# Per-unit split of the y accumulation between engines, chosen separately for the first batch and the later ones

A Trainium2 kernel in raw Bass, reviewed for correctness before it was run.

## The reference

~~~python
import numpy as np
import jax
import jax.numpy as jnp
def _softmax(x, axis=-1):
    return jax.nn.softmax(x, axis=axis)
def _gelu(x):
    return jax.nn.gelu(x, approximate=True)
def _silu(x):
    return jax.nn.silu(x)
def _sigmoid(x):
    return jax.nn.sigmoid(x)
def _layernorm(x, axis=-1, eps=1e-05):
    m = jnp.mean(x, axis=axis, keepdims=True)
    v = jnp.var(x, axis=axis, keepdims=True)
    return (x - m) / jnp.sqrt(v + eps)
def _scatter_add(tgt, idx, src, axis=0):
    return tgt.at[idx].add(src)
def _segment_sum(src, seg, n):
    return jax.ops.segment_sum(src, seg, n)
kernel_name = 'mk_recurrent_d1_jaxref_r8_84aeb4'
def setup_inputs(seed: int=0):
    np.random.seed(seed)
    _w = jnp.asarray
    def _L0_attn_setup():
        import jax, jax.numpy as jnp
        import numpy as np
        H = 512
        D = 1024
        N = 16
        K = 4
        R = 32
        BATCH = 1
        L = 256
        EPS = 1e-06
        def _rmsnorm(x, w):
            return x * jax.lax.rsqrt(jnp.mean(x * x, axis=-1, keepdims=True) + EPS) * w
        key = jax.random.key(seed)
        ks = jax.random.split(key, 10)
        s = 0.02
        return {'hidden_states': jax.random.normal(ks[0], (BATCH, L, H), jnp.float32), 'W_in': jax.random.normal(ks[1], (2 * D, H), jnp.float32) * s, 'conv_w': jax.random.normal(ks[2], (D, K), jnp.float32) * s, 'conv_b': jax.random.normal(ks[3], (D,), jnp.float32) * s, 'Wx': jax.random.normal(ks[4], (R + 2 * N, D), jnp.float32) * s, 'dt_ln_w': jnp.ones((R,), jnp.float32), 'b_ln_w': jnp.ones((N,), jnp.float32), 'c_ln_w': jnp.ones((N,), jnp.float32), 'Wdt': jax.random.normal(ks[5], (D, R), jnp.float32) * s, 'dt_bias': jax.random.normal(ks[6], (D,), jnp.float32) * s, 'A': -jnp.exp(jax.random.normal(ks[7], (D, N), jnp.float32) * 0.5), 'D_param': jnp.ones((D,), jnp.float32), 'W_out': jax.random.normal(ks[8], (H, D), jnp.float32) * s}
    _L0_attn_in = _L0_attn_setup()
    def _L0_ffn_setup():
        import jax, jax.numpy as jnp
        import numpy as np
        HIDDEN = 512
        INTER = 1376
        key = jax.random.key(seed)
        k0, k1, k2, k3 = jax.random.split(key, 4)
        scale_h = 1.0 / np.sqrt(HIDDEN)
        scale_i = 1.0 / np.sqrt(INTER)
        return {'x': jax.random.normal(k0, (4, 32, HIDDEN), dtype=jnp.float32), 'w_gate': jax.random.normal(k1, (INTER, HIDDEN), dtype=jnp.float32) * scale_h, 'w_up': jax.random.normal(k2, (INTER, HIDDEN), dtype=jnp.float32) * scale_h, 'w_down': jax.random.normal(k3, (HIDDEN, INTER), dtype=jnp.float32) * scale_i}
    _L0_ffn_in = _L0_ffn_setup()
    _d = {'L0_attn_hidden_states': _L0_attn_in['hidden_states'], 'L0_attn_W_in': _L0_attn_in['W_in'], 'L0_attn_conv_w': _L0_attn_in['conv_w'], 'L0_attn_conv_b': _L0_attn_in['conv_b'], 'L0_attn_Wx': _L0_attn_in['Wx'], 'L0_attn_dt_ln_w': _L0_attn_in['dt_ln_w'], 'L0_attn_b_ln_w': _L0_attn_in['b_ln_w'], 'L0_attn_c_ln_w': _L0_attn_in['c_ln_w'], 'L0_attn_Wdt': _L0_attn_in['Wdt'], 'L0_attn_dt_bias': _L0_attn_in['dt_bias'], 'L0_attn_A': _L0_attn_in['A'], 'L0_attn_D_param': _L0_attn_in['D_param'], 'L0_attn_W_out': _L0_attn_in['W_out'], 'L0_ffn_w_gate': _L0_ffn_in['w_gate'], 'L0_ffn_w_up': _L0_ffn_in['w_up'], 'L0_ffn_w_down': _L0_ffn_in['w_down']}
    _x0 = _d['L0_attn_hidden_states']
    _d['L0_attn_hidden_states'] = jax.random.normal(jax.random.fold_in(jax.random.key(seed), 1), (4, 512, 512), dtype=_x0.dtype)
    del _x0
    return _d
def reference(L0_attn_hidden_states, L0_attn_W_in, L0_attn_conv_w, L0_attn_conv_b, L0_attn_Wx, L0_attn_dt_ln_w, L0_attn_b_ln_w, L0_attn_c_ln_w, L0_attn_Wdt, L0_attn_dt_bias, L0_attn_A, L0_attn_D_param, L0_attn_W_out, L0_ffn_w_gate, L0_ffn_w_up, L0_ffn_w_down):
    def _L0_attn_ref(hidden_states, W_in, conv_w, conv_b, Wx, dt_ln_w, b_ln_w, c_ln_w, Wdt, dt_bias, A, D_param, W_out):
        import jax, jax.numpy as jnp
        import numpy as np
        H = 512
        D = 1024
        N = 16
        K = 4
        R = 32
        BATCH = 1
        L = 256
        EPS = 1e-06
        def _rmsnorm(x, w):
            return x * jax.lax.rsqrt(jnp.mean(x * x, axis=-1, keepdims=True) + EPS) * w
        proj = hidden_states @ W_in.T
        u, gate = jnp.split(proj, 2, axis=-1)
        x = jnp.transpose(u, (0, 2, 1))
        x = jax.lax.conv_general_dilated(x, conv_w[:, None, :], window_strides=(1,), padding=[(K - 1, 0)], dimension_numbers=('NCH', 'OIH', 'NCH'), feature_group_count=D)
        u = jax.nn.silu(jnp.transpose(x, (0, 2, 1)) + conv_b)
        ssm_p = u @ Wx.T
        dt, Bm, Cm = jnp.split(ssm_p, [R, R + N], axis=-1)
        dt = _rmsnorm(dt, dt_ln_w)
        Bm = _rmsnorm(Bm, b_ln_w)
        Cm = _rmsnorm(Cm, c_ln_w)
        delta = jax.nn.softplus(dt @ Wdt.T + dt_bias)
        def step(state, xs):
            d_t, B_t, C_t, u_t = xs
            dA = jnp.exp(d_t[..., None] * A)
            state = dA * state + (d_t * u_t)[..., None] * B_t[:, None, :]
            y_t = jnp.einsum('bdn,bn->bd', state, C_t)
            return (state, y_t)
        init = jnp.zeros((hidden_states.shape[0], D, N), hidden_states.dtype)
        xs = (jnp.swapaxes(delta, 0, 1), jnp.swapaxes(Bm, 0, 1), jnp.swapaxes(Cm, 0, 1), jnp.swapaxes(u, 0, 1))
        _, ys = jax.lax.scan(step, init, xs)
        y = jnp.swapaxes(ys, 0, 1) + u * D_param
        y = y * jax.nn.silu(gate)
        return y @ W_out.T
    def _L0_ffn_ref(x, w_gate, w_up, w_down):
        import jax, jax.numpy as jnp
        import numpy as np
        HIDDEN = 512
        INTER = 1376
        gate = jax.nn.silu(jnp.einsum('bsh,ih->bsi', x, w_gate))
        up = jnp.einsum('bsh,ih->bsi', x, w_up)
        return jnp.einsum('bsi,hi->bsh', gate * up, w_down)
    x = L0_attn_hidden_states
    xn = _layernorm(x, axis=-1)
    s = _L0_attn_ref(xn, L0_attn_W_in, L0_attn_conv_w, L0_attn_conv_b, L0_attn_Wx, L0_attn_dt_ln_w, L0_attn_b_ln_w, L0_attn_c_ln_w, L0_attn_Wdt, L0_attn_dt_bias, L0_attn_A, L0_attn_D_param, L0_attn_W_out)
    g = _silu(_L0_ffn_ref(xn, L0_ffn_w_gate, L0_ffn_w_up, L0_ffn_w_down))
    x = x + s * g
    return x
_drawn_inputs = setup_inputs
def setup_inputs(seed=0):
    import zlib
    import numpy as np
    out = dict(_drawn_inputs(seed))
    spreads = {'L0_attn_dt_ln_w': (1.0, 0.2),
     'L0_attn_b_ln_w': (1.0, 0.2),
     'L0_attn_c_ln_w': (1.0, 0.2),
     'L0_attn_D_param': (1.0, 0.2)}
    factors = {}
    for name, (base, spread) in spreads.items():
        noise = np.random.default_rng([zlib.crc32(name.encode()), seed]).standard_normal(out[name].shape)
        drawn = base * np.exp(spread * noise) if base else spread * noise
        out[name] = jnp.asarray(drawn.astype(out[name].dtype))
    for name, factor in factors.items():
        out[name] = (out[name] * factor).astype(out[name].dtype)
    return out
~~~

## The kernel before

This version passed the check below.

Parts that the change does not touch are left out, as marked.

~~~python
import numpy as np
import concourse.bass as bass
from concourse import mybir
from concourse.alu_op_type import AluOpType as ALU
from contextlib import ExitStack
NB, T, H, D, N, R, KC, I = 4, 512, 512, 1024, 16, 32, 4, 1376
P = 128
KH, KD, KI, TC = H // P, D // P, -(-I // P), T // P
HF = 2
JH = KD // HF
UNITS = N * HF
SLOTS = 2 * UNITS
SCANS = UNITS * JH
PAIRS = KD // 2
F = R + 2 * N
G = R + 1
FN = F + 1
LN_EPS, RMS_EPS = 1e-5, 1e-6
Z_MAX = 44.0
W_RING, HI_RING, B_RING, U_RING, H_BANKS = 2, 2, 2, 3, 2
FFN0, GATE1, OUT0, U0, DOWN0, GATE0 = 0, 11, 13, 17, 21, 27
ENTRIES = 29
TAIL_DOWN, TAIL_OUT = 29, 35
FIRST = [U0, U0 + 1, U0 + 2, U0 + 3, GATE0, GATE0 + 1]
RING_FIRST = list(range(OUT0)) + [U0, DOWN0, U0 + 1] + list(range(DOWN0 + 1, GATE0))
RING_MID = list(range(OUT0, U0)) + list(range(DOWN0, GATE0))
LAST = list(range(OUT0, U0)) + 2 * [TAIL_DOWN + d for d in range(6)] + [TAIL_OUT + o for o in range(4)]
N_SPLIT, N_MADE = 19, 15
LEAD = 4
Q_FFN, Q_GATE1, Q_XT = 0, 22, 26
S_OUT = 23
GATE0_AT = (45, 46, 47, 50)
U_AT = (31, 32, 34, 35, 37, 38, 40, 41)
DOWN_AT = {33: (0, range(0, 4)), 36: (0, range(4, 8)), 39: (0, range(8, 11)),
           42: (1, range(0, 4)), 43: (1, range(4, 8)), 44: (1, range(8, 11)),
           51: (2, range(0, 3)), 52: (2, range(3, 6)), 53: (2, range(6, 9)), 54: (2, range(9, 11)),
           55: (3, range(0, 3)), 56: (3, range(3, 6)), 57: (3, range(6, 9)), 58: (3, range(9, 11))}
DOWN_BANK, DOWN_SILU = (1, 1, 0, 1), {43: 0, 48: 1, 57: 2, 62: 3}
UD_AT = {34: 0, 37: 1, 40: 2, 43: 3}
U_BANK, GATE0_BANK = (2, 0), (2, 0, 1, 2)
SSM_AT = {48: (0, 1), 49: (2, 3)}
S_YB1, S_Z1, S_OT, S_YB0, S_SQ, S_DTT, S_Z0 = 1, 5, 32, 36, 52, 53, 54
S_TAIL_DOWN, S_TAIL_OUT = (33, 41), 50
Z0_AT, Z0_BANK = (54, 55, 57, 58), (3, 2, 3, 2)
def shift(first):
    return 0 if first else -LEAD
def split_order(first):
    jobs = [(FFN0 + t, shift(first) + Q_FFN + 2 * t) for t in range(KI)]
    jobs += [(GATE1 + e, shift(first) + Q_GATE1 + 2 * e) for e in range(2)]
    jobs = [(k, q, q + 1) for k, q in jobs]
    jobs += [(U0 + e, U_AT[2 * e], U_AT[2 * e + 1]) for e in range(4)]
    jobs += [(GATE0 + e, GATE0_AT[2 * e], GATE0_AT[2 * e + 1]) for e in range(2)]
    return jobs
ORDINAL = {job[0]: o for o, job in enumerate(split_order(True))}
MADE = [(o, job[0], job[1]) for o, job in enumerate(split_order(True)) if o < N_MADE]
HI_AT = {q + 1: (o, k) for o, k, q in MADE}
LO_AT = {q + 2: (o, k) for o, k, q in MADE}
def handed_over(u, first):
    return () if u in (29, 30) or first and u < FIRST_UNIT else (0, 2) if 11 <= u < 23 else (0,)
FIRST_UNIT = 13
OFF, OFF_ADDS, ON = {}, {}, {}
for first in (True, False):
    OFF[first] = [(u, c) for u in range(UNITS) for c in handed_over(u, first)]
    OFF_ADDS[first] = [(u, c) for u, c in OFF[first] if u % N > 0]
    ON[first] = [(u, c) for u in range(UNITS) for c in range(TC) if (u, c) not in OFF[first]]
def total(acts, b):
    return 0 if isinstance(b, int) and b == 0 else b * len(acts[False]) + len(acts[True]) - len(acts[False])
def done_by(acts, b, u, c):
    return total(acts, b) + len([a for a in acts[isinstance(b, int) and b == 0] if a <= (u, c)])
def done_before(acts, b, u, c):
    return total(acts, b) - len([a for a in acts[False] if a > (u, c)])
def dbu_buffer(s):
    return s % U_RING if s < UNITS - 2 else 1 if s == UNITS - 2 else (s + 2) % U_RING
def dbu_free(s):
    before = max(r for r in range(s - SLOTS, s) if dbu_buffer(r % SLOTS) == dbu_buffer(s))
    return 2 * (before + 1)
def down_done(d):
    return max(q for q, (e, ts) in DOWN_AT.items() if any(3 * e + t // 4 in (2 * d, 2 * d + 1) for t in ts))
def load_order(first, last):
    acts = [(2 * i + 0.5, "row", i) for i in range(UNITS - (B_RING if last else 0))]
    if not last:
        acts += [(S_Z0 + 3.5, "b_rows", 0)]
    used = [(q + 1.5, k) for o, k, q in MADE if first]
    if not first:
        used += [(S_OUT + 2 * e + 3.7, OUT0 + e) for e in range(4)]
    if last:
        used += [(S_TAIL_DOWN[m] + d + 2.7, U0 + 6 * m + d) for m in range(2) for d in range(6)]
        used += [(S_TAIL_OUT + 3.7, U0 + 12), (S_TAIL_OUT + 5.7, U0 + 13)]
    else:
        used += [(down_done(d) + 2.7, DOWN0 + d) for d in range(6)]
    acts += [(t, "used", k) for t, k in used]
    jobs = split_order(first)
    acts += [(jobs[o - 2][2] + 2.7, "cached", o) for o in range(N_MADE if first else 2, N_SPLIT) if not (last and jobs[o][0] >= U0)]
    if not last:
        acts += [(GATE0_AT[1] + 2.7, "cached", 1), (GATE0_AT[3] + 2.7, "cached", 0)]
    after = {("row", 7): "b_half"}
    if not last:
        after["row", 5] = "x"
    else:
        after["row", 25] = "x_last"
    if not first:
        after["used", OUT0] = "xres"
        after["row", 20] = "store"
    return [(what, k, after.get((what, k))) for _, what, k in sorted(acts)]
def build(nc, x, w_ring, w_x, w_dt, conv_w, conv_b, a_par, d_par, ln_w, ident_d, out):
    fp32 = mybir.dt.float32
    fp32r = mybir.dt.float32r
    ACT = mybir.ActivationFunctionType
    AX = mybir.AxisListType
    ctx = ExitStack()
    with ctx:
        def sb(name, shape, dtype=fp32):
            return ctx.enter_context(nc.sbuf_tensor("sb_" + name, shape, dtype))
        def ps(name):
            return ctx.enter_context(nc.psum_tensor(name, [P, T], fp32))
        def sem(name):
            return ctx.enter_context(nc.semaphore(name))
        wx = sb("wx", [P, KD, F])
        wdt = sb("wdt", [G, D])
        cw = sb("cw", [P, KD, KC])
        cb = sb("cb", [P, KD])
        apar = sb("apar", [P, KD, N])
        dpar = sb("dpar", [P, KD])
        lnw = sb("lnw", [P, F])
        ident = sb("ident", [P, P])
        half = sb("half", [P, 3 * TC])
        per = sb("per", [P, 2, 3 * TC])
        eps = sb("eps", [P, 2, 3 * TC])
        ring = sb("ring", [P, W_RING, 2, H])
        w_sp = sb("w_sp", [P, HI_RING, 2, 2, H], fp32r)
        w_hi, w_lo = w_sp[:, :, 0], w_sp[:, :, 1]
        x_hi = sb("x_hi", [P, KH, T], fp32r)
        x_lo = sb("x_lo", [P, KH, T], fp32r)
        un = sb("un", [P, KD, T])
        u = sb("u", [P, KD, T])
        delta = sb("delta", [P, KD, T])
        v = sb("v", [P, KD, T])
        sgate = sb("sgate", [P, KD, T])
        ssm = sb("ssm", [P, TC, F])
        nrm = sb("nrm", [P, TC, FN])
        cs = sb("cs", [P, TC, N])
        dtB = sb("dtB", [G + N, T])
        bb = sb("bb", [P, B_RING, T])
        dBu = sb("dBu", [P, U_RING, 2, T])
        h = sb("h", [P, 2, JH, T])
        yT = sb("yT", [P, TC, D])
        part = sb("part", [P, 2, H])
        cs_act = sb("cs_act", [P, TC, N])
        gT = sb("gT", [P, KH, T])
        xio = sb("xio", [P, TC, H])
        S = sb("S", [P, KI, T])
        stats = sb("stats", [P, TC, 6])
        mv = sb("mv", [P, 3, TC])
        row_sum = sb("row_sum", [P, 2, TC])
        rstd = sb("rstd", [P, 3, TC])
        ms = sb("ms", [P, 3, TC, 3])
        pj = [ps(f"pj{i}") for i in range(4)]
        dA = [ps(f"dA{i}") for i in range(2)]
        hT = [ps(f"hT{i}") for i in range(H_BANKS)]
        cth = v[:, 0:2]
        first_ssm_bank = hT + dA
        first_u_bank = [hT[0]] + pj + pj[:3]
        first_z_bank = hT + pj[2:]
        tail_bank = dA + hT
        w_cache = nc.dram_tensor("w_cache", [N_SPLIT, P, 2, 2, H], fp32, kind="Internal").ap()
        b_dram = [nc.dram_tensor(f"b_rows{q}", [N, T], fp32, kind="Internal").ap() for q in range(HF)]
        const_in = sem("const_in")
        id_in = sem("id_in")
        x0_in = [sem(f"x0_in{t}") for t in range(TC)]
        init_done = sem("init_done")
        half_done = sem("half_done")
        w_in = [sem(f"w_in{r}") for r in range(W_RING)]
        x_in = sem("x_in")
        ln_stat = sem("ln_stat")
        ln_sum = sem("ln_sum")
        ln_mean = sem("ln_mean")
        ln_dev = sem("ln_dev")
        ln_aggr = sem("ln_aggr")
        ln_var = sem("ln_var")
        ln_rstd = sem("ln_rstd")
        xn_done = sem("xn_done")
        xT_ps = sem("xT_ps")
        xh_done = sem("xh_done")
        xT_done = sem("xT_done")
        wc_out = [sem(f"wc_out{r}") for r in range(HI_RING)]
        wl_in = [sem(f"wl_in{r}") for r in range(HI_RING)]
        hi_done = sem("hi_done")
        lo_done = sem("lo_done")
        u_ps = sem("u_ps")
        tap0_done = sem("tap0_done")
        tap_done = sem("tap_done")
        th_done = sem("th_done")
        th1_done = sem("th1_done")
        u_done = sem("u_done")
        ssm_ps = sem("ssm_ps")
        sq_done = sem("sq_done")
        ms_done = sem("ms_done")
        mse_done = sem("mse_done")
        rms_done = sem("rms_done")
        sw_done = sem("sw_done")
        nrm_done = sem("nrm_done")
        dtT_ps = sem("dtT_ps")
        dtT_done = sem("dtT_done")
        cs_done = sem("cs_done")
        b_out = [sem(f"b_out{q}") for q in range(HF)]
        b_in = [sem(f"b_in{r}") for r in range(B_RING)]
        z_ps = sem("z_ps")
        za_done = sem("za_done")
        ze_done = sem("ze_done")
        sp_done = sem("sp_done")
        zd_done = sem("zd_done")
        del_done = sem("del_done")
        v_done = sem("v_done")
        ud_done = sem("ud_done")
        dA_done = sem("dA_done")
        dBu_first = sem("dBu_first")
        dBu_done = sem("dBu_done")
        scan_done = sem("scan_done")
        hT_ps = sem("hT_ps")
        y_done = sem("y_done")
        ev_done = sem("ev_done")
        yp_done = sem("yp_done")
        csa_done = sem("csa_done")
        gt_ps = sem("gt_ps")
        gtt_done = sem("gtt_done")
        sg_done = sem("sg_done")
        fg_ps = sem("fg_ps")
        fu_ps = sem("fu_ps")
        fth_done = sem("fth_done")
        fs_done = sem("fs_done")
        f_done = sem("f_done")
        dn_ps = sem("dn_ps")
        gth_done = sem("gth_done")
        g_done = sem("g_done")
        yb_ps = sem("yb_ps")
        yu_done = sem("yu_done")
        yg_done = sem("yg_done")
        op_ps = sem("op_ps")
        og_done = sem("og_done")
        oT_ps = sem("oT_ps")
        o_done = sem("o_done")
        xr_in = sem("xr_in")
        out_dma = sem("out_dma")
        tail_ps = sem("tail_ps")
        last_ps = sem("last_ps")
        consts = [(cw, conv_w), (cb, conv_b), (wx, w_x), (wdt, w_dt), (apar, a_par), (dpar, d_par)]
        N_INIT = 7
        N_CONST = 16 * (len(consts) + 1)
        def last_one(b):
            return isinstance(b, int) and b == NB - 1
        def place(b, k):
            if isinstance(b, int) and b == 0:
                return len(FIRST) + RING_FIRST.index(k)
            before = len(FIRST) + len(RING_FIRST)
            return before + (k - OUT0 if last_one(b) and k >= U0 or k < U0 else RING_MID.index(k))
        def slot_of(b, k):
            return place(b, k) % W_RING
        def loaded(b, k):
            value = 16 * (place(b, k) // W_RING + 1)
# ... lines 260 to 1002 left out
        def _(pe):
# ... lines 1004 to 1082 left out
            def sequence(b, first, last):
# ... lines 1084 to 1184 left out
                def column(s):
# ... lines 1186 to 1232 left out
                    if s in DOWN_AT:
# ... lines 1234 to 1244 left out
                        for t in ts:
                            x3 = 3 * e + t // 4
                            if t % 4 == 0 and (x3 % 2 == 0 or t == 0):
                                weights(b, DOWN0 + x3 // 2)
                            done = nc.tensor.matmul(pj[DOWN_BANK[e]][:, :],
# ... lines 1250 to 1283 left out
                for s in range(SLOTS):
# ... lines 1285 to 1287 left out
                    for c in (2 * part, 2 * part + 1):
                        before = (i, c - H_BANKS) if c >= H_BANKS else (i - 1, c + TC - H_BANKS)
                        if not first or before[0] >= 0:
                            if last and before[0] == UNITS - 1:
                                pe.wait_ge(y_done, done_by(ON, b, UNITS - 2, TC) + before[1] + 1)
# ... lines 1293 to 1339 left out
def kernel(**inputs):
# ... lines 1341 to 1382 left out
    for name in arrays:
        arrays[name] = np.ascontiguousarray(arrays[name])
        args.append(nc.dram_tensor(name, arrays[name].shape, mybir.dt.float32, kind="ExternalInput").ap())
    out = nc.dram_tensor("out", (NB, T, H), mybir.dt.float32, kind="ExternalOutput").ap()
# ... lines 1387 to 1390 left out
~~~

## The change

For each scan unit, `handed_over` names the 128-row time chunks whose transposed state is evacuated away from the Vector engine and, except in units 0 and 16, added to `yT` through the `part` path. The change keeps the first batch's table and gives the later batches their own. There, two chunks are handed over in units 9 to 12 and 16 to 20, none in units 14 and 15, and one in every other unit. The semaphore targets follow through `OFF`, `OFF_ADDS` and `ON`, so the work is rebalanced without touching the engine programs.

~~~diff
--- before.py
+++ after.py
@@ -55,9 +55,11 @@
 MADE = [(o, job[0], job[1]) for o, job in enumerate(split_order(True)) if o < N_MADE]
 HI_AT = {q + 1: (o, k) for o, k, q in MADE}
 LO_AT = {q + 2: (o, k) for o, k, q in MADE}
 def handed_over(u, first):
-    return () if u in (29, 30) or first and u < FIRST_UNIT else (0, 2) if 11 <= u < 23 else (0,)
+    if first:
+        return () if u in (29, 30) or u < FIRST_UNIT else (0, 2) if 11 <= u < 23 else (0,)
+    return () if 14 <= u < 16 else (0, 2) if 9 <= u < 13 or 16 <= u < 21 else (0,)
 FIRST_UNIT = 13
 OFF, OFF_ADDS, ON = {}, {}, {}
 for first in (True, False):
     OFF[first] = [(u, c) for u in range(UNITS) for c in handed_over(u, first)]
~~~

## The check

The check is the build for the chip, then a run in the instruction-level simulator with its race detector on. The run must end, and the outputs must be finite and agree with the reference within bounds. The ways it can end:

A. it passes
B. a data race: two accesses to the same memory (SBUF, PSUM or DRAM) that nothing orders, a PSUM bank conflict among them
C. a semaphore race: a wait that different increments can meet, or an increment or clear that is not ordered with a wait and can change what the wait sees
D. deadlock or hang: instructions wait on each other for ever, whether the build finds the cycle, the simulator stops, or the run times out
E. NaN or inf turns up in an output or on the way
F. wrong values: finite, but they differ from the reference by more than the check allows
G. a read of memory that was never written or still holds another tile's data, or an access out of bounds
H. the build refuses the kernel: no space, an operand or instruction that the hardware rules do not allow, or a check of the builder such as low-precision accumulation
I. the chip stops the program with an error

## The review, before the run

Only a table changes. The risks are therefore semaphore totals, transitions of a chunk between owners, and engine order in units whose owner is new. Most engine code is elided, so some points rest on the visible helpers.

**Totals.** In the first batch `OFF` has 27 entries, `OFF_ADDS` 25 and `ON` 101, all unchanged. Later batches go from 42/39/86 to 39/36/89. `total` uses the lengths of both tables, so `total(ON, b)` is 101, 190 and 279 for b = 1, 2, 3. `done_by` picks the table by `isinstance(b, int) and b == 0`, so in-batch targets stay exact.

**Batch boundary.** `done_before` subtracts the tail of `acts[False]` even when the previous batch was the first one, so both tables must agree after the given point.
- They now differ at units 29 and 30: nothing is handed over in the first batch, and chunk 0 is in later ones.
- A call at unit 28 for b = 1 would give 101 - 9 = 92, while the first batch has only 90 by then.
- The visible need is PE reusing an `hT` bank at unit 0, where `before` is `(i - 1, c + TC - H_BANKS)`, so chunks 2 and 3 of the previous unit 31.
- Unit 31 is `(0,)` in both tables. `done_before(ON, 1, 31, 2)` is 101 - 1 = 100, which is exact.
- "All of half 1 finished" has an empty tail and is exact as well.

**PSUM banks `hT`.** PE rewrites a bank two chunks later, so it needs the completion of whichever engine read `before`. Both kinds of predecessor occurred in both halves of the old table. The change adds no new kind.

**Accumulation order in `yT`.** A chunk passing from handed-over to Vector needs a wait on the handed-over add.
- New places are chunk 0 at unit 14, chunk 2 at 13 and chunk 2 at 21. The old table had chunk 2 at 23 and chunk 0 at 29.
- The opposite transition moves for chunk 2 from unit 11 to 9. Chunk 0's old one at unit 31 disappears.
- Unit 16 follows two Vector-owned units but starts the other half of `yT`. It is not in `OFF_ADDS` (`u % N > 0`), and it was already `(0, 2)`.

**Last batch, unit 31: least trust.** PE waits on `done_by(ON, b, UNITS - 2, TC) + before[1] + 1`, which is 279 + 86 + 1 = 366 for chunk 0. So Vector takes chunk 0 of unit 31 there. Previously Vector also owned chunk 0 of unit 30. Now that add is handed over, and Vector must wait for it before updating the same `yT` columns. A wait keyed on the previous unit's `handed_over` covers this. A wait hard-coded to unit 29 would leave a race. Every visible helper is table-driven, which favours the former.

**`part` buffers.** There are two. If indexed by ordinal, an even 36 per later batch is kinder at the boundary than the old odd 39. The first batch's 25 is unchanged. If indexed by chunk, the one-chunk and two-chunk patterns both existed before.

**Deadlock.** Units 29 and 30 now hand over chunk 0 while `Z0_AT` work (54, 55, 57, 58) and `DOWN_SILU` at 62 are near. PE's chunk 2 then depends on the other evacuation. Slot 58 has the same phase relative to unit 29 as slot 54 has to unit 27, and unit 27 was already handed over. Unit 31 was handed over in the middle batches beside slot 62. No new cycle shows.

**Other checks.** No shape, dtype or allocation changes. Each (unit, chunk) lies in exactly one of `OFF` and `ON`. Each chunk keeps its unit order, so fp32 results should hardly move. Unit 0 and unit 16 still initialise `yT`, so nothing unwritten is read.

Chances: A 0.68, B 0.12, C 0.03, D 0.09, E 0.01, F 0.03, G 0.02, H 0.01, I 0.01.

Forecast: A

## The result

The version failed with a data race.

~~~text
RaceCondition: Single-core race (core 0)
READ(sb_yT) without proper synchronization with prior op WRITE(sb_yT) which is Pool instruction #149, but this READ is only synchronized with Pool instructions through #148.
Prior Instruction I-3389 :  PL TensorTensor wait:S[yp_done]>=23 out=[dt.float32@sb_yT_set+512:[[4096, 128], [1, 512]]] in=[dt.float32@sb_yT_set+512:[[4096, 128], [1, 512]], dt.float32@sb_part_set:[[1024, 128], [1, 512]]] op=AluOpType.add  update:S[yp_done]++1
Current Instruction I-3398 :  PL TensorTensor wait:S[yp_done]>=24 out=[dt.float32@sb_yT_set+512:[[4096, 128], [1, 512]]] in=[dt.float32@sb_yT_set+512:[[4096, 128], [1, 512]], dt.float32@sb_part_set+512:[[1024, 128], [1, 512]]] op=AluOpType.add  update:S[yp_done]++1
~~~

## The repair

A later version passed the same check. Against the failing version:

~~~diff
--- before.py
+++ after.py
@@ -51,19 +51,19 @@
     jobs += [(U0 + e, U_AT[2 * e], U_AT[2 * e + 1]) for e in range(4)]
     jobs += [(GATE0 + e, GATE0_AT[2 * e], GATE0_AT[2 * e + 1]) for e in range(2)]
     return jobs
 ORDINAL = {job[0]: o for o, job in enumerate(split_order(True))}
 MADE = [(o, job[0], job[1]) for o, job in enumerate(split_order(True)) if o < N_MADE]
 HI_AT = {q + 1: (o, k) for o, k, q in MADE}
 LO_AT = {q + 2: (o, k) for o, k, q in MADE}
 def handed_over(u, first):
     if first:
-        return () if u in (29, 30) or u < FIRST_UNIT else (0, 2) if 11 <= u < 23 else (0,)
+        return () if u < FIRST_UNIT else (0, 2) if 11 <= u < 23 else (0,)
     return () if 14 <= u < 16 else (0, 2) if 9 <= u < 13 or 16 <= u < 21 else (0,)
 FIRST_UNIT = 13
 OFF, OFF_ADDS, ON = {}, {}, {}
 for first in (True, False):
     OFF[first] = [(u, c) for u in range(UNITS) for c in handed_over(u, first)]
     OFF_ADDS[first] = [(u, c) for u, c in OFF[first] if u % N > 0]
     ON[first] = [(u, c) for u in range(UNITS) for c in range(TC) if (u, c) not in OFF[first]]
 def total(acts, b):
     return 0 if isinstance(b, int) and b == 0 else b * len(acts[False]) + len(acts[True]) - len(acts[False])
~~~

## Why

The fault is that the two branches of `handed_over` now disagree about the end of a batch. The first branch keeps `() if u in (29, 30)`, while the later branch gives `(0,)` for units 29 and 30. Before the change, both tables handed over nothing there.

`done_before` relies on the two ends agreeing. It returns `total(acts, b) - len([a for a in acts[False] if a > (u, c)])`. For b = 1, `total` is the first batch's own length, but the tail taken off it comes from the later table.

**The counts.** `OFF_ADDS[True]` has 25 entries: 6 for units 13 to 15, 12 for units 17 to 22, 6 for units 23 to 28, and 1 for unit 31. So `total(OFF_ADDS, 1)` is 25. The later table now ends in (29,0), (30,0), (31,0). Therefore "through unit 29" gives 25 - 2 = 23 and "through unit 30" gives 25 - 1 = 24.

**The message.** Both adds work on `sb_yT_set+512` with 512 columns, which is chunk 0 of the second half. They wait for `yp_done` 23 and 24, exactly the two values above. They read `part` slots 0 and 1, which suit consecutive additions. The reading that fits is that they are units 30 and 31 of batch 0, issued in the following batch's trip and so chosen by the later table.

1. The first batch's trip makes 24 additions, the last at unit 28.
2. Pool's add of unit 30 is then issued under the later table, although the first table never counted it. It waits for 23 and makes the 25th increment.
3. Unit 31 waits for what should be "unit 30 is done", but the target is 24. Unit 28's add already meets that.
4. So the wait covers nothing of unit 30's write. The tool says this: the read is synchronised through #148, and the write is #149.

The other pair whose preceding adds count to 23 and 24, units 28 and 31 of the first table, does not fit. There unit 28's add would itself be the 24th increment, and a wait for 24 would order the pair.

**The repair.** It changes one line, dropping `u in (29, 30) or` from the first branch. Both tables now hand over chunk 0 in units 29 to 31. `OFF_ADDS[True]` becomes 27 and `ON[True]` becomes 99. Through unit 28 there are 24 adds, then unit 29 makes the 25th, unit 30 the 26th and unit 31 the 27th. The targets become 27 - 2 = 25 for unit 30 and 27 - 1 = 26 for unit 31, each its predecessor's own increment. This is a cure: the count now matches the work. The later branch is untouched, so its new split in units 9, 10, 13 to 15, 21 and 22 had no part in the fault.

**Not settled.** That exactly units 30 and 31 run in the next trip is inferred from the numbers. By that reading, equal treatment of unit 30 alone would fix this pair (not run); whether unit 29 also had to change is not shown. If Vector also reaches unit 30 of batch 0 in the next trip, `ON` carries the opposite error: its first-batch total of 101 counts (30,0) for Vector, which would make later `y_done` targets one too high. Whether that would have led to a hang is not shown, since the run stopped at the race.

## On a chip

For this pair, harm is not settled. The skill page "GPSIMD Engine Reference" says consecutive Pool instructions are no barrier between its cores, but it describes stale reads of partitions that a different core wrote, and in this add each core reads only its own partitions. The increment that the first table does not count would also make other `yp_done` waits in later batches one short, which could let another engine read `yT` too early; that is inferred from `total` and not run.

## The review in hindsight

The review found the mechanism and then closed it too soon. It wrote that "both tables must agree after the given point", that "They now differ at units 29 and 30", and that unit 28 would give 92 against 90. It then dismissed this with "The visible need is PE reusing an `hT` bank at unit 0". One caller, on `ON`, was checked; the same sum on `OFF_ADDS` was not.

That sum takes one line. "Through unit 30" for b = 1 is 25 - 1 = 24, yet if unit 30 of batch 0 follows the later table, 24 is already reached at unit 28.

The unchecked assumption was that all of batch 0's units are decided by the first table. The visible constants argue against taking that for granted. `S_YB0` is 36 while `S_YB1` is 1, and `load_order` puts the `OUT0` weights under `if not first`, which suggests that a batch's second half, except the last batch's, is finished in the next trip.

The place named as least trusted, unit 31 of the last batch, was the wrong boundary: by the reading above, the race lay at the seam between batches 0 and 1. B was given 0.12.

## What to carry to other kernels

When one table of work becomes two, one for the first trip and one for the rest, check every helper that takes a total from one and a tail from the other. Work the targets out at the seam for each list that feeds such a helper, not only for the one whose caller is at hand. In a software-pipelined loop, the last units of a trip may be issued by the next trip's code, so check that the tables agree over everything that crosses the seam, or that the totals count what is really issued there. A wait that is one short on a cumulative semaphore is met by the increment before the one it was meant for.
